# A change to a kernel

A Trainium2 kernel in Tile for eight cores. Each change is traced through the code before it is run; then its result is given, and at the end why.

## The inputs

From the reference program:

~~~python
kernel_name = 'mk_decoder_postln_d1_seqx_r4_b66292'
~~~

The reference program's inputs, by name, type and shape, before any split over the cores:

~~~text
x: bfloat16 [8, 512, 256]
ctx_1024: bfloat16 [8, 512, 256]
mask_Bx16xSxS2_ff0: bfloat16 [8, 16, 512, 512]
L0_attn_Wq_amp: bfloat16 [256, 256]
L0_attn_Wk_amp: bfloat16 [256, 256]
L0_attn_Wq_phi: bfloat16 [256, 256]
L0_attn_Wk_phi: bfloat16 [256, 256]
L0_attn_Wv: bfloat16 [256, 256]
L0_attn_Wo: bfloat16 [256, 256]
L0_attn_score_log_scale: bfloat16 [16]
L0_xattn_W_q: bfloat16 [256, 512]
L0_xattn_W_k: bfloat16 [256, 512]
L0_xattn_W_v: bfloat16 [256, 256]
L0_xattn_W_o: bfloat16 [256, 256]
L0_xattn_lambda_q1: bfloat16 [16, 16]
L0_xattn_lambda_k1: bfloat16 [16, 16]
L0_xattn_lambda_q2: bfloat16 [16, 16]
L0_xattn_lambda_k2: bfloat16 [16, 16]
L0_xattn_rms_scale: bfloat16 [16]
L0_ffn_w_router: bfloat16 [256]
L0_ffn_w_block: bfloat16 [256, 256]
~~~

## The kernel

This version passes the check below. Parts that the changes do not touch are left out, as marked.

~~~python
import contextlib
from collections import deque
import concourse.bass as bass
import concourse.tile as tile
from concourse import mybir
F32 = mybir.dt.float32
BF = mybir.dt.bfloat16
I32 = mybir.dt.int32
ACT = mybir.ActivationFunctionType
ALU = mybir.AluOpType
AX = mybir.AxisListType
ET = mybir.EngineType
PI = 3.1415925
# ... lines 14 to 16 left out
        "x": (b, None, None),
        "ctx_1024": (b, None, None),
        "mask_Bx16xSxS2_ff0": (b, None, None, None),
    }
def bc(ap, n):
    return ap.unsqueeze(len(ap.shape)).broadcast_to(list(ap.shape) + [n])
def kernel(tc, ins, outs):
    nc = tc.nc
    out = outs[0]
    T, V, S, G, D = nc.tensor, nc.vector, nc.scalar, nc.gpsimd, nc.sync
    QB = [(0, 96), (96, 96), (192, 64)]
    with contextlib.ExitStack() as stack:
# ... lines 29 to 35 stand in the diff
        def const(shape, dt, name, tag=None):
            return cp.tile(shape, dt, name=name, tag=tag or name)
        def load_w(key, eng, cols):
            t = const([128, 2, cols], BF, "w_" + key)
            eng.dma_start(out=t[:], in_=ins[key].rearrange("(b p) d -> p b d", p=128))
            return t
        x_sb = const([128, 4, 256], BF, "x_sb")
        lsl = const([128, 16], BF, "lsl")
        S.dma_start(out=lsl[:], in_=ins["L0_attn_score_log_scale"][:].partition_broadcast(128))
        D.dma_start(out=x_sb[:], in_=ins["x"][0].rearrange("(t p) d -> p t d", p=128))
        w_qa = load_w("L0_attn_Wq_amp", S, 256)
        w_ka = load_w("L0_attn_Wk_amp", D, 256)
        w_qp = load_w("L0_attn_Wq_phi", S, 256)
        w_kp = load_w("L0_attn_Wk_phi", D, 256)
        S.preload_act_table_set("exp_and_others")
        w_v = load_w("L0_attn_Wv", D, 256)
        ctx_sb = const([128, 4, 256], BF, "ctx_sb")
        D.dma_start(out=ctx_sb[:], in_=ins["ctx_1024"][0].rearrange("(t p) d -> p t d", p=128))
        xw_k = load_w("L0_xattn_W_k", D, 512)
        w_o = load_w("L0_attn_Wo", D, 256)
        xw_v = load_w("L0_xattn_W_v", D, 256)
        xw_q = load_w("L0_xattn_W_q", D, 512)
        lams = const([128, 4, 256], BF, "lams")
        for i, key in enumerate(("lambda_q1", "lambda_k1", "lambda_q2", "lambda_k2")):
            D.dma_start(out=lams[:, i, :], in_=ins["L0_xattn_" + key][:, :].flatten().partition_broadcast(128))
        rms = const([128, 16], BF, "rms")
        D.dma_start(out=rms[:], in_=ins["L0_xattn_rms_scale"][:].partition_broadcast(128))
        xw_o = load_w("L0_xattn_W_o", D, 256)
# ... lines 64 to 73 stand in the diff
        S.activation(esl[:], lsl[:], ACT.Exp)
        tri = const([128, 128], BF, "tri")
        G.memset(tri[:], 1.0)
        G.affine_select(out=tri[:], in_=tri[:], compare_op=ALU.is_ge, fill=0.0, base=0,
                        pattern=[[1, 128]], channel_multiplier=-1)
        identf = const([128, 128], F32, "identf")
        G.tensor_copy(identf[:], ident[:])
        vaug = const([128, 4, 16, 17], BF, "vaug")
        xv = const([128, 4, 2, 16, 17], BF, "xv")
        V.memset(vaug[:, :, :, 16:17], 1.0)
        V.memset(xv[:, :, :, :, 16:17], 1.0)
        onesf = const([128, 128], F32, "onesf")
        V.memset(onesf[:], 1.0)
        onesb = const([128, 1], BF, "onesb")
        V.memset(onesb[:], 1.0)
# ... lines 89 to 95 stand in the diff
                for b in range(2):
# ... lines 97 to 103 stand in the diff
            for i in range(2):
                for b in range(2):
                    T.transpose(pt[:, i, b * 128:(b + 1) * 128], src[:, tp * 2 + b, i * 128:(i + 1) * 128], ident[:])
            (S.copy if ev == "a" else V.tensor_copy)(dst[:, :, tp * 256:(tp + 1) * 256], pt[:])
        def proj(j0, tp):
            p = ps.tile([128, 2, 512], F32, name="pj", tag="sc")
            for t2 in range(2):
                tb = tp * 2 + t2
                for ib in range(2):
# ... lines 113 to 126 stand in the diff
        rq = const([128, 4, 32], F32, "rq")
        def rsqrt_dve(y, v, n, shape=None):
            nv = wp.tile([128, n], F32, name="nw_v")
            t = wp.tile([128, n], F32, name="nw_t")
            V.tensor_scalar(nv[:], v, -0.5, None, op0=ALU.mult)
            V.tensor_single_scalar(t[:].bitcast(I32), v.bitcast(I32), 1, op=ALU.logical_shift_right)
            V.tensor_scalar(y.bitcast(I32), t[:].bitcast(I32), -1, 0x5F3759DF, op0=ALU.mult, op1=ALU.add)
            for _ in range(3):
                V.tensor_tensor(t[:], y, y, op=ALU.mult)
                V.tensor_tensor(t[:], t[:], nv[:], op=ALU.mult)
                V.scalar_tensor_tensor(y, t[:], 1.5, y, op0=ALU.add, op1=ALU.mult)
        def norm_sq(tp, eng):
            sl = slice(tp * 2, tp * 2 + 2)
            af = amp[:, sl, :].rearrange("p t f -> p (t f)")
            eng.tensor_tensor(sq[:, sl].rearrange("p t h d -> p (t h d)"), af, af, op=ALU.mult)
            eng.tensor_tensor(sq8[:, sl], sq[:, sl, :, 0:8], sq[:, sl, :, 8:16], op=ALU.add)
        def norm_rs(tp):
            sl = slice(tp * 2, tp * 2 + 2)
            v = wp.tile([128, 64], F32, name="nrm_v")
            V.tensor_reduce(out=ss[:, sl, :], in_=sq8[:, sl], axis=AX.X, op=ALU.add)
            V.tensor_scalar(v[:], ss[:, sl, :].rearrange("p t h -> p (t h)"), 1.0 / 16, 1e-6, op0=ALU.mult, op1=ALU.add)
            rsqrt_dve(rq[:, sl, :].rearrange("p t h -> p (t h)"), v[:], 64)
            V.scalar_tensor_tensor(rq[:, sl, 0:16], rq[:, sl, 0:16], 0.25,
                                   esl[:].unsqueeze(1).broadcast_to([128, 2, 16]), op0=ALU.mult, op1=ALU.mult)
        def norm_an(tp, eng):
            sl = slice(tp * 2, tp * 2 + 2)
            eng.tensor_tensor(an[:, sl].rearrange("p t (h d) -> p (t h) d", d=16),
                              amp[:, sl, :].rearrange("p t (h d) -> p (t h) d", d=16),
                              bc(rq[:, sl, :].rearrange("p t h -> p (t h)"), 16), op=ALU.mult)
        def prod(tp, s, src):
            sl = slice(tp * 2, tp * 2 + 2)
            V.tensor_tensor(qk[:, sl, :, s, :].rearrange("p t h d -> p (t h) d"),
                            an[:, sl, :].rearrange("p t (h d) -> p (t h) d", d=16),
                            src[:, sl, :].rearrange("p t (h d) -> p (t h) d", d=16), op=ALU.mult)
        def qk_tr(tp, cg):
            pt = ps.tile([128, 2, 2, 2, 128], BF, name="ptqk", tag="ms")
            for a in range(2):
                for b in range(2):
                    c = a * 4 + cg * 2 + b
                    for t in range(2):
# ... lines 167 to 172 stand in the diff
        def vproj(tb):
            p = ps.tile([128, 256], F32, name="pv", tag="ms")
# ... lines 175 to 180 stand in the diff
        transpose_w(wT[:, :, 3, :], w_ka, "v")
        pa0 = proj(2, 0)
        transpose_x(xT, x_sb, 1)
        pa1 = proj(2, 1)
        S.activation(amp[:, 0:2, :], pa0[:], ACT.Softplus)
        transpose_w(wT[:, :, 0, :], w_qp, "v")
        transpose_w(wT[:, :, 1, :], w_kp, "v")
        S.activation(amp[:, 2:4, :], pa1[:], ACT.Softplus)
# ... lines 189 to 238 stand in the diff
            G.tensor_tensor(dst, tmp[:, 0:n], mhalf[:, 0:n], op=ALU.pow)
        ov = {}
        cur = {}
        def self_units(hf):
            res = []
            o = wp.tile([128, 2, 256], BF, name="oself")
            ov["s", hf] = o
            step = 2 if hf == 0 else 1
            for g in range(2):
                for h0 in range(g * 8, g * 8 + 8, step):
                    res.append(self_unit(hf, g, h0, h0 == g * 8, h0 + step == g * 8 + 8, o))
            return res
        def self_unit(hf, g, h0, first, last, o):
            st = {}
            def scores():
                sp = st["sp"] = ps.tile([128, 2, 512], F32, name="sps", tag="sc")
                if hf == 0:
                    for kb, off in ((0, 0), (1, 256)):
# ... lines 257 to 284 stand in the diff
                pr = st["pr"]
                if first:
                    cur["av"] = ps.tile([128, 2, 8, 17], F32, name="avs", tag="av")
                a = cur["av"]
                fl = [first]
                def mm(outp, l, r, stop):
                    T.matmul(outp, l, r, start=fl[0], stop=stop, skip_group_check=True)
                    fl[0] = False
                if hf == 0:
                    for i in range(2):
                        for qb, kb, o_ in ((0, 0, 0), (1, 0, 128), (1, 1, 256)):
                            mm(a[:, qb, h0 + i - g * 8, :], pr[:, i, o_:o_ + 128], vaug[:, kb, h0 + i, :], qb == kb)
                else:
                    for qb, kb, o_ in ((0, 0, 0), (0, 1, 256), (0, 2, 512), (1, 0, 128), (1, 1, 384), (1, 2, 640), (1, 3, 768)):
                        mm(a[:, qb, h0 - g * 8, :], pr[:, o_:o_ + 128], vaug[:, kb, h0, :], kb == qb + 2)
                if last:
                    rr = rself[:, hf, g]
                    V.reciprocal(rr, a[:, :, :, 16])
                    V.tensor_tensor(o[:, :, g * 128:(g + 1) * 128].rearrange("p q (h d) -> p q h d", d=16),
# ... lines 304 to 310 stand in the diff
            def f1():
                pt = ps.tile([128, 2, 2, 128], BF, name="pt3", tag="ms")
                for ib in range(2):
                    for qb in range(2):
                        T.transpose(pt[:, ib, qb, :], o[:, qb, ib * 128:(ib + 1) * 128], ident[:])
                oT = st["oT"] = wp.tile([128, 2, 256], BF, name="oT")
                V.tensor_copy(oT[:], pt[:].rearrange("p a b c -> p a (b c)"))
            def f2():
                p = st["p"] = ps.tile([128, 2, 256], F32, name="po", tag="ms")
                first = True
                for qb in range(2):
                    T.matmul(p[:, qb, :], ident[:], x_sb[:, hf * 2 + qb, :], start=first, stop=False, skip_group_check=True)
                    first = False
                    for ib in range(2):
                        T.matmul(p[:, qb, :], st["oT"][:, ib, qb * 128:(qb + 1) * 128], woT[:, ib, :], start=False,
# ... lines 326 to 333 left out
            def f3():
                for i in range(2):
                    V.tensor_scalar(x1[:, hf * 2 + i, :], st["p"][:, i, :], st["mv"][:, i, 0:1], st["rs"][:, i:i + 1],
                                    op0=ALU.subtract, op1=ALU.mult)
                V.tensor_copy(x1b[:, sl, :], x1[:, sl, :])
            def f4():
                pt = ps.tile([128, 2, 2, 128], BF, name="pt4", tag="ms")
                for ib in range(2):
                    for qb in range(2):
                        T.transpose(pt[:, ib, qb, :], x1b[:, hf * 2 + qb, ib * 128:(ib + 1) * 128], ident[:])
                x1T = st["x1T"] = wp.tile([128, 2, 256], BF, name="x1T")
                V.tensor_copy(x1T[:], pt[:].rearrange("p a b c -> p a (b c)"))
                st["qz"] = wp.tile([128, 4, 256], BF, name="qz")
            def f5(cc):
                def f():
                    p = ps.tile([128, 2, 256], F32, name="pq", tag="ms")
                    for i in range(2):
                        c = cc * 2 + i
                        for ib in range(2):
                            T.matmul(p[:, i, :], xw_q[:, ib, c * 128:(c + 1) * 128], st["x1T"][:, ib, :], start=(ib == 0), stop=(ib == 1))
                    V.tensor_scalar(st["qz"][:, cc * 2:cc * 2 + 2, :], p[:], 0.25, None, op0=ALU.mult)
                return f
# ... lines 356 to 371 stand in the diff
        mload = deque((hf, h) for hf in range(2) for h in heads)
        def load_mask():
            if not mload:
                return
            hf, h = mload.popleft()
            t = mp.tile([128, 3, 512], BF, name="mst")
            mst[hf, h] = t
            v = msrc[0, h, hf * 256:(hf + 1) * 256, :]
            D.dma_start(out=t[0:96, 0:2, :], in_=v[0:192, :].rearrange("(b p) k -> p b k", p=96))
            D.dma_start(out=t[0:96, 2, :], in_=v[160:256, :])
            c, j = divmod(h, 4)
            D.dma_start(out=t[96:128, :, :], in_=kT[32 * j:32 * j + 32, c, :].unsqueeze(1).broadcast_to([32, 3, 512]))
        def x_units(hf):
            o = wp.tile([128, 2, 256], BF, name="ox")
            ov["x", hf] = o
            return [x_unit(hf, cp2, j, kb, o) for cp2 in range(2) for j in range(4) for kb in range(4)]
        def x_unit(hf, cp2, j, kb, o):
            st = {}
            def scores():
                sp = st["sp"] = ps.tile([128, 2, 2, 256], F32, name="spx", tag="sc")
                for i in range(2):
                    c = cp2 * 2 + i
                    for b, (off, n) in enumerate(QB):
# ... lines 395 to 400 stand in the diff
                pr = st["pr"] = pp.tile([128, 2, 2, 256], BF, name="prX", tag="pr")
                S.activation(pr[:], st["sp"][:], ACT.Exp)
            def av():
                pr = st["pr"]
                if kb == 0:
                    cur["avx"] = ps.tile([128, 2, 2, 2, 17], F32, name="avx", tag="av")
                a = cur["avx"]
                first = kb == 0
                for i in range(2):
                    c = cp2 * 2 + i
                    for s in range(2):
                        for qb in range(2):
                            T.matmul(a[:, qb, i, s, :], pr[:, i, s, qb * 128:(qb + 1) * 128], xv[:, kb, s, 4 * c + j, :],
                                     start=first, stop=(kb == 3), skip_group_check=True)
                            first = False
                if kb == 3:
                    x_norm(a)
            def x_norm(a):
                rr = rx[:, hf, cp2, j]
# ... lines 420 to 423 left out
                d = wp.tile([128, 4, 16], F32, name="dx")
# ... lines 425 to 427 left out
                V.tensor_tensor(dsq[:], d[:], d[:], op=ALU.mult)
                s4 = wp.tile([128, 4], F32, name="s4")
                V.tensor_reduce(out=s4[:], in_=dsq[:], axis=AX.X, op=ALU.add)
                r4 = wp.tile([128, 4], F32, name="r4")
                pow_half(r4[:], s4[:], 1.0 / 16, 4)
                def fin():
                    V.tensor_tensor(o[:].rearrange("p q (c j d) -> p q c j d", c=4, j=4)[:, :, cp2 * 2:cp2 * 2 + 2, j, :],
                                    d[:].rearrange("p (q h) d -> p q h d", q=2), bc(r4[:].rearrange("p (q h) -> p q h", q=2), 16), op=ALU.mult)
                    if j == 3:
                        fx = fin_x[hf]
                        if cp2 == 0:
# ... lines 439 to 446 stand in the diff
        def x_finish(hf):
            sl = slice(hf * 2, hf * 2 + 2)
            st = {}
            def tr(ib):
                pt = ps.tile([128, 2, 128], BF, name="pt5", tag="ms")
                for qb in range(2):
                    T.transpose(pt[:, qb, :], ov["x", hf][:, qb, ib * 128:(ib + 1) * 128], ident[:])
                V.tensor_copy(st["oT"][:, ib, :], pt[:].rearrange("p a b -> p (a b)"))
            def half0():
                st["oT"] = wp.tile([128, 2, 256], BF, name="oT")
                tr(0)
            def g1():
                tr(1)
            def g2():
                oT = st["oT"]
                p = st["p"] = ps.tile([128, 2, 256], F32, name="po", tag="ms")
                pT = st["pT"] = ps.tile([128, 2, 256], F32, name="poT", tag="ms")
                first = True
                for qb in range(2):
                    for src in (x1b, x1lo):
                        T.matmul(p[:, qb, :], ident[:], src[:, hf * 2 + qb, :], start=first, stop=False, skip_group_check=True)
                        first = False
                first = True
                for eb in range(2):
                    for qb in range(2):
                        T.matmul(pT[:, eb, qb * 128:(qb + 1) * 128], x1b[:, hf * 2 + qb, eb * 128:(eb + 1) * 128], ident[:],
                                 start=first, stop=False, skip_group_check=True)
                        first = False
                for ib in range(2):
                    for qb in range(2):
                        T.matmul(p[:, qb, :], oT[:, ib, qb * 128:(qb + 1) * 128], xwo[:, ib, :], start=False, stop=(ib == 1), skip_group_check=True)
                for ib in range(2):
                    for eb in range(2):
                        T.matmul(pT[:, eb, :], xwo[:, ib, eb * 128:(eb + 1) * 128], oT[:, ib, :], start=False, stop=(ib == 1), skip_group_check=True)
                s6 = wp.tile([128, 2, 6], F32, name="lnst")
                mv = st["mv"] = wp.tile([128, 2, 2], F32, name="lnmv")
                rs = st["rs"] = wp.tile([128, 2], F32, name="lnrs")
                for i in range(2):
                    V.bn_stats(s6[:, i, :], p[:, i, :])
                    V.bn_aggr(mv[:, i, :], s6[:, i, :])
                pow_half(rs[:], mv[:, :, 1], 1.0, 2)
                raw = st["raw"] = wp.tile([128, 2], F32, name="raw")
# ... lines 489 to 495 stand in the diff
                raw = st["raw"]
                V.scalar_tensor_tensor(raw[:], mv[:, :, 0], nswr[:], raw[:], op0=ALU.mult, op1=ALU.add)
                V.tensor_tensor(sc[:, sl], raw[:], rs[:], op=ALU.mult)
                dg = wp.tile([128, 2, 128], F32, name="dg", bufs=1)
                for i in range(2):
                    V.tensor_scalar(dg[:, i, :], identf[:], sc[:, hf * 2 + i:hf * 2 + i + 1], None, op0=ALU.mult)
                st["dg"] = dg
                for i in range(2):
                    V.tensor_scalar(x2[:, hf * 2 + i, :], p[:, i, :], mv[:, i, 0:1], rs[:, i:i + 1], op0=ALU.subtract, op1=ALU.mult)
            def g4():
                pb = st["pb"] = ps.tile([128, 256], F32, name="pb", tag="ms")
                for i in range(2):
                    T.matmul(pb[:, i * 128:(i + 1) * 128], onesf[:], st["dg"][:, i, :], start=True, stop=True)
                ph = ps.tile([128, 2, 256], F32, name="ph", tag="ms")
                for qb in range(2):
                    for ib in range(2):
                        T.matmul(ph[:, qb, :], st["xrT"][:, ib, qb * 128:(qb + 1) * 128], wbc[:, ib, :], start=(ib == 0), stop=(ib == 1))
                if hf == 0:
                    h = st["h"] = const([128, 2, 256], F32, "h0")
                    for i in range(2):
                        V.tensor_scalar(h[:, i, :], ph[:, i, :], st["rs"][:, i:i + 1], None, op0=ALU.mult)
                else:
                    st["ph"] = ph
                t2 = wp.tile([128, 2], F32, name="t2")
                r2 = wp.tile([128, 2], F32, name="r2")
                G.tensor_tensor(t2[:], st["rs"][:], st["rs"][:], op=ALU.mult)
                G.tensor_tensor(t2[:], t2[:], st["mv"][:, :, 1], op=ALU.mult)
                pow_half(r2[:], t2[:], 4.0, 2)
                for i in range(2):
                    G.tensor_scalar(yb[:, hf * 2 + i, :], x2[:, hf * 2 + i, :], 2.0, r2[:, i:i + 1], op0=ALU.mult, op1=ALU.mult)
# ... lines 526 to 537 stand in the diff
                    for i in range(2):
                        S.activation(g[:, i, :], st["ph"][:, i, :], ACT.Gelu_apprx_tanh, scale=st["rs"][:, i:i + 1])
            def ln3():
                g = st["g"]
                z = wp.tile([128, 2, 256], F32, name="z", tag="z")
                s6 = wp.tile([128, 2, 6], F32, name="lnst")
                mv = wp.tile([128, 2, 2], F32, name="lnmv")
                rs = wp.tile([128, 2], F32, name="lnrs")
                nb = wp.tile([128, 2], F32, name="lnnb")
                (G if hf == 0 else V).tensor_tensor(z[:], g[:], x2[:, sl, :], op=ALU.add)
                for i in range(2):
                    V.bn_stats(s6[:, i, :], z[:, i, :])
                    V.bn_aggr(mv[:, i, :], s6[:, i, :])
# ... lines 551 to 561 stand in the diff
            return lambda: transpose_x(ctxT, ctx_sb, tp)
        def k_proj(c):
            def f():
                p = ps.tile([128, 512], F32, name="pk", tag="ms")
                for ib in range(2):
                    T.matmul(p[:], xw_k[:, ib, c * 128:(c + 1) * 128], ctxT[:, ib, :], start=(ib == 0), stop=(ib == 1))
                V.tensor_copy(kT[:, c, :], p[:])
            return f
        def xv_proj(tb):
            def f():
                p = ps.tile([128, 256], F32, name="pxv", tag="ms")
                for ib in range(2):
                    T.matmul(p[:], ctxT[:, ib, tb * 128:(tb + 1) * 128], xw_v[:, ib, :], start=(ib == 0), stop=(ib == 1))
                V.tensor_copy(xv[:, tb, 0, :, 0:16], p[:].rearrange("p (h d) -> p h d", d=16))
                G.tensor_tensor(xv[:, tb, 1, :, 0:16], xv[:, tb, 0, :, 0:16], bc(nlam[:], 16), op=ALU.mult)
            return f
        def lam():
            lp = wp.tile([128, 2, 256], F32, name="lp", tag="z")
            l2 = wp.tile([128, 2, 16], F32, name="l2")
            lv = lams[:].rearrange("p (a b) c -> p a b c", b=2)
            G.tensor_tensor(lp[:], lv[:, :, 0, :], lv[:, :, 1, :], op=ALU.mult)
            V.tensor_reduce(out=l2[:], in_=lp[:].rearrange("p a (h d) -> p a h d", d=16), axis=AX.X, op=ALU.add)
            S.activation(l2[:], l2[:], ACT.Exp)
            V.tensor_tensor(nlam[:], l2[:, 1, :], l2[:, 0, :], op=ALU.subtract)
            V.tensor_scalar(nlam[:], nlam[:], -0.8, None, op0=ALU.add)
        def wo_scale():
            rrow = wp.tile([128, 128], F32, name="rrow", bufs=1)
            G.tensor_tensor(rrow[:].rearrange("p (a d) -> p a d", d=16), rms[:].unsqueeze(1).broadcast_to([128, 8, 16]),
                            identf[:].rearrange("p (a d) -> p a d", d=16), op=ALU.mult)
            rcol = wp.tile([128, 1], F32, name="rcol")
            V.tensor_reduce(out=rcol[:], in_=rrow[:], axis=AX.X, op=ALU.add)
            V.tensor_scalar(xwo[:], xw_o[:], rcol[:], 0.2, op0=ALU.mult, op1=ALU.mult)
        def wb_center():
            pm = ps.tile([128, 256], F32, name="pm", tag="ms")
            for ib in range(2):
                T.matmul(pm[:], ones256[:], w_b[:, ib, :], start=(ib == 0), stop=(ib == 1))
            for ib in range(2):
                V.tensor_tensor(wbc[:, ib, :], w_b[:, ib, :], pm[:], op=ALU.subtract)
            V.tensor_reduce(out=nswr[:], in_=wr[:], axis=AX.X, op=ALU.add)
            V.tensor_scalar(nswr[:], nswr[:], -1.0, None, op0=ALU.mult)
# ... lines 602 to 650 stand in the diff
        g1, g2, g3, g4 = f1["steps"]
        f0["gelu"]()
        g1()
        g2()
        g3()
        g4()
        f1["gelu"]()
        f0["ln3"]()
        pb = f1["st"]["pb"]
        rAB = wp.tile([128, 2], F32, name="rAB")
        rBB = wp.tile([128, 2], F32, name="rBB")
        cab = cp.tile([128, 2, 256], BF, name="cab")
        for i in range(2):
            V.tensor_scalar(cab[:, i, :], pb[:], sc[:, i:i + 1], None, op0=ALU.is_gt)
            V.tensor_reduce(out=rAB[:, i:i + 1], in_=cab[:, i, :], axis=AX.X, op=ALU.add)
        pc = ps.tile([128, 2], F32, name="pc", tag="av")
        for b in range(2):
            for i in range(2):
                T.matmul(pc[:, b:b + 1], cab[:, i, b * 128:(b + 1) * 128], onesb[:], start=(b == 0 and i == 0), stop=(i == 1), skip_group_check=True)
        f1["own"](rBB)
        f1["ln3"]()
        sel = cp.tile([128, 4], F32, name="sel")
        V.tensor_tensor(rAB[:], rAB[:], rAA[:], op=ALU.add)
        V.tensor_scalar(sel[:, 0:2], rAB[:], 383.5, None, op0=ALU.is_lt)
        V.scalar_tensor_tensor(sel[:, 2:4], rBB[:], 127.5, pc[:], op0=ALU.subtract, op1=ALU.is_lt)
        y = cp.tile([128, 4, 256], BF, name="y")
# ... lines 677 to 683 stand in the diff
            cc.wait_inc(recv, 16, acquire=[every[:]])
        for r in range(8):
            eng = nc.sync if r % 2 == 0 else nc.scalar
            eng.dma_start(out=out[r].rearrange("(t p) d -> p t d", p=128), in_=every[:, r, :].rearrange("p (t d) -> p t d", t=4))
~~~

## The check

Each version is built for the chip and then run in the instruction-level simulator with its race detector on. The run must end, and the outputs must be finite and agree with the reference within bounds. A version can fail by a data race, a semaphore race, a deadlock, NaN or inf, wrong values, a read of memory that it has not written, or a refusal by the build. The simulator fills memory that was never written with NaN and refuses most reads of bytes that still belong to an earlier tile. Tile gives a tile its slot at its first write; tiles of one tag take their slots in the order in which the code first writes them, while other ready work may be reordered; a deadlock over slots is found when the kernel is built. The race detector takes semaphore waits and drains, with what follows from them, as order. Queue order serves between TensorE's matmuls and transposes, except in the row-tile case below; on another engine it does not order a compute instruction's write after an earlier compute instruction's read, whatever the distance. It also counts as data races, when nothing orders them, two engines on one PSUM bank and 32-partition quadrant, reads included; two matmuls from different row tiles of one tiling mode into one bank and quadrant; and two Pool instructions in which different Q7 cores both read or both write the same 16 partitions, the cores being counted from each operand's start partition. A wait on an engine's compute instruction covers its earlier compute instructions. Most reads of SBUF or PSUM bytes last written under another tensor's name are refused, padding included.

## Change 1, to the kernel above

~~~diff
--- before.py
+++ after.py
@@ -29,7 +29,7 @@
         cp = stack.enter_context(tc.sbuf_pool(name="const", bufs=1))
         wp = stack.enter_context(tc.sbuf_pool(name="work", bufs=2))
         pp = stack.enter_context(tc.sbuf_pool(name="pp", bufs=6))
-        mp = stack.enter_context(tc.sbuf_pool(name="mp", bufs=11))
+        mp = stack.enter_context(tc.sbuf_pool(name="mp", bufs=8))
         ps = stack.enter_context(tc.psum_pool(name="ps", bufs=2))
         order = contextlib.ExitStack()
         order.enter_context(tc.manual_schedule(engines={ET.PE, ET.Activation, ET.DVE, ET.Pool, ET.SP}))
@@ -64,10 +64,14 @@
         wr = const([128, 256], BF, "wr")
         D.dma_start(out=wr[:], in_=ins["L0_ffn_w_router"][:].partition_broadcast(128))
         w_b = load_w("L0_ffn_w_block", D, 256)
+        qp = const([128, 4, 4, 512], BF, "qp")
+        warm = const([128, 512], BF, "warm")
+        V.memset(warm[:], 0.0)
         ident = const([128, 128], BF, "ident")
         G.memset(ident[:], 0.0)
         G.affine_select(out=ident[:], in_=ident[:], compare_op=ALU.not_equal, fill=1.0, base=0,
                         pattern=[[-1, 128]], channel_multiplier=1)
+        V.memset(qp[:].rearrange("p a b c -> p (a b c)"), 0.0)
         halfpi = const([128, 1], F32, "halfpi")
         V.memset(halfpi[:], PI / 2)
         esl = const([128, 16], F32, "esl")
@@ -89,7 +93,6 @@
         mhalf = const([128, 16], F32, "mhalf")
         V.memset(mhalf[:], -0.5)
         mov = [const([128, 4, 2, 256], BF, f"mov{j}") for j in range(4)]
-        tie = const([128, 2, 256], F32, "tie")
         def transpose_w(dst, w, ev):
             pt = ps.tile([128, 2, 256], BF, name="ptw", tag="ms")
             for i in range(2):
@@ -97,7 +100,7 @@
                     T.transpose(pt[:, i, b * 128:(b + 1) * 128], w[:, b, i * 128:(i + 1) * 128], ident[:])
             (S.copy if ev == "a" else V.tensor_copy)(dst, pt[:])
         xT = const([128, 2, 512], BF, "xT")
-        wT = const([128, 2, 4, 256], BF, "wT", tag="te")
+        wT = const([128, 2, 4, 256], BF, "wT")
         wvT = const([128, 2, 256], BF, "wvT")
         def transpose_x(dst, src, tp, ev="v"):
             pt = ps.tile([128, 2, 256], BF, name="ptx", tag="ms")
@@ -113,14 +116,13 @@
                     T.matmul(p[:, t2, :], xT[:, ib, tb * 128:(tb + 1) * 128],
                              wT[:, ib, j0:j0 + 2, :].rearrange("p a b -> p (a b)"), start=(ib == 0), stop=(ib == 1))
             return p
-        ph2 = cp.tile([128, 2, 4, 512], F32, name="ph2", tag="big")
+        ph2 = cp.tile([128, 2, 4, 512], F32, name="ph2", tag="p1")
         tph, aph = ph2[:, 0], ph2[:, 1]
-        sn = const([128, 4, 512], BF, "sn", tag="tb")
-        cs = const([128, 4, 512], BF, "cs", tag="tc")
+        pb16 = cp.tile([128, 4, 4, 512], BF, name="pb16", tag="p2")
+        sn, cs, an = pb16[:, 0], pb16[:, 1], pb16[:, 2]
+        sq = pb16[:, 3].rearrange("p t (h d) -> p t h d", d=16)
         amp = const([128, 4, 512], BF, "amp")
-        sq = const([128, 4, 32, 16], BF, "sq", tag="ta")
         sq8 = const([128, 4, 32, 8], BF, "sq8")
-        an = const([128, 4, 512], BF, "an", tag="td")
         qk = const([128, 4, 32, 2, 16], BF, "qk")
         qkT = const([128, 8, 512], BF, "qkT")
         ss = const([128, 4, 32], F32, "ss")
@@ -167,6 +169,9 @@
                         T.transpose(pt[:, a, b, t, :], qk[:, tp * 2 + t, c * 4:c * 4 + 4].rearrange("p h s d -> p (h s d)"), ident[:])
             V.tensor_copy(qkT[:].rearrange("p (a c) t -> p a c t", a=2)[:, :, cg * 2:cg * 2 + 2, tp * 256:(tp + 1) * 256],
                           pt[:].rearrange("p a b t q -> p a b (t q)"))
+            for j in range(4):
+                r = slice(32 * j, 32 * j + 32)
+                V.tensor_copy(qp[r, j, cg * 2:cg * 2 + 2, tp * 256:(tp + 1) * 256], qkT[r, cg * 2:cg * 2 + 2, tp * 256:(tp + 1) * 256])
         def absphi(tp):
             sl = slice(tp * 2, tp * 2 + 2)
             V.tensor_single_scalar(aph[:, sl, :].bitcast(I32), tph[:, sl, :].bitcast(I32), 0x7FFFFFFF, op=ALU.bitwise_and)
@@ -175,6 +180,11 @@
             for ib in range(2):
                 T.matmul(p[:], xT[:, ib, tb * 128:(tb + 1) * 128], wvT[:, ib, :], start=(ib == 0), stop=(ib == 1))
             V.tensor_copy(vaug[:, tb, :, 0:16], p[:].rearrange("p (h d) -> p h d", d=16))
+        def spin(n):
+            pw = ps.tile([128, 512], F32, name="pw", tag="av")
+            for _ in range(n):
+                T.matmul(pw[:], warm[:, 0:128], warm[:], start=True, stop=True)
+        spin(8)
         transpose_x(xT, x_sb, 0)
         transpose_w(wT[:, :, 2, :], w_qa, "a")
         S.preload_act_table_set("softplus")
@@ -189,50 +199,46 @@
         S.preload_act_table_set("silu_and_others")
         norm_sq(0, V)
         norm_sq(1, G)
-        for j in range(4):
-            m = mov[j]
-            G.memset(m[96:128].rearrange("p a b c -> p (a b c)"), 0.0)
-            mi = m[0:96].rearrange("p a b c -> p (a b) c")
-            G.tensor_copy(mi[:, :, 0:96], ident[0:96, 0:96].unsqueeze(1).broadcast_to([96, 8, 96]))
-            G.tensor_copy(mi[:, :, 96:192], ident[0:96, 0:96].unsqueeze(1).broadcast_to([96, 8, 96]))
-            G.tensor_copy(mi[:, :, 192:256], ident[0:96, 32:96].unsqueeze(1).broadcast_to([96, 8, 64]))
         pp0 = proj(0, 0)
         pp1 = proj(0, 1)
         norm_rs(0)
         S.activation(tph[:, 0:2, :], pp0[:], ACT.Tanh)
+        S.activation(tph[:, 2:4, :], pp1[:], ACT.Tanh)
+        S.activation(sn[:, 0:2, :], tph[:, 0:2, :], ACT.Sin, scale=PI)
         absphi(0)
+        S.activation(cs[:, 0:2, :], aph[:, 0:2, :], ACT.Sin, scale=-PI, bias=halfpi[:])
+        S.activation(sn[:, 2:4, :], tph[:, 2:4, :], ACT.Sin, scale=PI)
         norm_an(0, V)
-        transpose_w(wvT[:], w_v, "v")
-        S.activation(sn[:, 0:2, :], tph[:, 0:2, :], ACT.Sin, scale=PI)
-        S.activation(cs[:, 0:2, :], aph[:, 0:2, :], ACT.Sin, scale=-PI, bias=halfpi[:])
-        vproj(0)
-        vproj(1)
-        S.activation(tph[:, 2:4, :], pp1[:], ACT.Tanh)
+        absphi(1)
+        S.activation(cs[:, 2:4, :], aph[:, 2:4, :], ACT.Sin, scale=-PI, bias=halfpi[:])
         prod(0, 1, sn)
         prod(0, 0, cs)
-        absphi(1)
-        S.activation(sn[:, 2:4, :], tph[:, 2:4, :], ACT.Sin, scale=PI)
-        S.activation(cs[:, 2:4, :], aph[:, 2:4, :], ACT.Sin, scale=-PI, bias=halfpi[:])
+        transpose_w(wvT[:], w_v, "v")
         S.preload_act_table_set("exp_and_others")
         qk_tr(0, 0)
+        vproj(0)
         qk_tr(0, 1)
+        vproj(1)
+        norm_rs(1)
+        norm_an(1, G)
         rself = const([128, 2, 2, 2, 8], F32, "rself")
         rx = const([128, 2, 2, 4, 8], F32, "rx")
-        x1 = const([128, 4, 256], F32, "x1", tag="td")
+        xf = cp.tile([128, 4, 4, 256], F32, name="xf", tag="p1")
+        x1, x2, yb, dy = xf[:, 0], xf[:, 1], xf[:, 2], xf[:, 3]
         x1b = const([128, 4, 256], BF, "x1b")
-        x1lo = const([128, 4, 256], BF, "x1lo", tag="te")
-        x2 = const([128, 4, 256], F32, "x2", tag="tc")
-        yb = const([128, 4, 256], F32, "yb", tag="ta")
-        dy = const([128, 4, 256], F32, "dy", tag="tb")
+        x1lo = const([128, 4, 256], BF, "x1lo")
         sc = const([128, 4], F32, "sc")
         ctxT = const([128, 2, 512], BF, "ctxT")
         kT = const([128, 4, 512], BF, "kT")
-        woT = const([128, 2, 256], BF, "woT")
-        xwo = const([128, 2, 256], BF, "xwo")
+        woT = const([128, 2, 256], BF, "woT", tag="w_L0_attn_Wq_amp")
+        xwo = const([128, 2, 256], BF, "xwo", tag="w_L0_attn_Wk_amp")
         nlam = const([128, 16], F32, "nlam")
         nswr = const([128, 1], F32, "nswr")
-        wbc = const([128, 2, 256], BF, "wbc")
+        wbc = const([128, 2, 256], BF, "wbc", tag="w_L0_attn_Wq_phi")
         bg = deque()
+        pend = deque()
+        posts = deque()
+        slot = [0]
         def pow_half(dst, src, scale, n):
             tmp = wp.tile([128, 16], F32, name="rst")
             G.tensor_scalar(tmp[:, 0:n], src, scale, 1e-5, op0=ALU.mult, op1=ALU.add)
@@ -257,28 +263,30 @@
                         n = 256 - 128 * kb
                         for i in range(2):
                             c, j = divmod(h0 + i, 4)
-                            r = slice(32 * j, 32 * j + 32)
-                            T.matmul(sp[:, i, off:off + n], qkT[r, 4 + c, kb * 128:(kb + 1) * 128],
-                                     qkT[r, c, kb * 128:256], start=True, stop=True, tile_position=(32 * j, 0))
+                            T.matmul(sp[:, i, off:off + n], qkT[:, 4 + c, kb * 128:(kb + 1) * 128],
+                                     qp[:, j, c, kb * 128:256], start=True, stop=True)
                 else:
                     c, j = divmod(h0, 4)
-                    r = slice(32 * j, 32 * j + 32)
                     spf = sp[:].rearrange("p a b -> p (a b)")
                     for kb in range(4):
                         off = (0, 256, 512, 768)[kb]
                         n = 128 if kb == 3 else 256
-                        T.matmul(spf[:, off:off + n], qkT[r, 4 + c, kb * 128:(kb + 1) * 128],
-                                 qkT[r, c, 512 - n:512], start=True, stop=True, tile_position=(32 * j, 0))
+                        T.matmul(spf[:, off:off + n], qkT[:, 4 + c, kb * 128:(kb + 1) * 128],
+                                 qp[:, j, c, 512 - n:512], start=True, stop=True)
             def exp():
                 sp = st["sp"]
                 if hf == 0:
                     pr = st["pr"] = pp.tile([128, 2, 384], BF, name="prA", tag="pr")
                     S.activation(pr[:], sp[:, :, 0:384], ACT.Exp)
+                else:
+                    pr = st["pr"] = pp.tile([128, 896], BF, name="prB", tag="pr")
+                    S.activation(pr[:], sp[:].rearrange("p a b -> p (a b)")[:, 0:896], ACT.Exp)
+            def post():
+                pr = st["pr"]
+                if hf == 0:
                     dv = pr[:].rearrange("p i (b q) -> p i b q", q=128)[:, :, 0::2, :]
                     V.tensor_tensor(dv, dv, tri[:].unsqueeze(1).unsqueeze(1).broadcast_to([128, 2, 2, 128]), op=ALU.mult)
                 else:
-                    pr = st["pr"] = pp.tile([128, 896], BF, name="prB", tag="pr")
-                    S.activation(pr[:], sp[:].rearrange("p a b -> p (a b)")[:, 0:896], ACT.Exp)
                     dv = pr[:].rearrange("p (b q) -> p b q", q=128)[:, 4:7:2, :]
                     G.tensor_tensor(dv, dv, tri[:].unsqueeze(1).broadcast_to([128, 2, 128]), op=ALU.mult)
             def av():
@@ -304,7 +312,7 @@
                                     a[:, :, :, 0:16], bc(rr, 16), op=ALU.mult)
                     if g == 1:
                         bg.extend(self_finish(hf, o))
-            return scores, exp, av, 3
+            return scores, exp, post, av, 3
         def self_finish(hf, o):
             sl = slice(hf * 2, hf * 2 + 2)
             st = {}
@@ -356,16 +364,16 @@
             def f6():
                 ov["q", hf] = st["qz"]
                 if hf == 0:
-                    load_mov(0)
+                    for j in range(4):
+                        load_mov(0, j)
                 for t in range(hf * 2, hf * 2 + 2):
                     G.tensor_tensor(x1lo[:, t, :], x1[:, t, :], x1b[:, t, :], op=ALU.subtract)
-            return [f1, f2, f3, f4, f5(0), f5(1), f6]
-        def load_mov(hf):
+            return [f1, None, f2, None, None, f3, None, None, f4, None, f5(0), f5(1), f6]
+        def load_mov(hf, j):
             qz = ov["q", hf]
-            for j in range(4):
-                for s in range(2):
-                    r = 32 * j + 16 * s
-                    D.dma_start(out=mov[j][96 + 16 * s:112 + 16 * s, :, s, :], in_=qz[r:r + 16, :, :])
+            for s in range(2):
+                r = 32 * j + 16 * s
+                D.dma_start(out=mov[j][96 + 16 * s:112 + 16 * s, :, s, :], in_=qz[r:r + 16, :, :])
         msrc = ins["mask_Bx16xSxS2_ff0"]
         mst = {}
         heads = [4 * (2 * cp2 + i) + j for cp2 in range(2) for j in range(4) for i in range(2)]
@@ -395,6 +403,8 @@
                         T.matmul(sp[:, i, :, off:off + n], mst[hf, 4 * c + j][:, b, kb * 128:(kb + 1) * 128],
                                  mov[j][:, c, :, off:off + n], start=True, stop=True)
                 if kb == 3:
+                    if hf == 0 and cp2 == 1:
+                        load_mov(1, j)
                     load_mask()
                     load_mask()
             def exp():
@@ -439,8 +449,8 @@
                             bg.append(fx["half0"])
                         else:
                             bg.extend(fx["rest"])
-                bg.append(fin)
-            return scores, exp, av, 2
+                posts.append((slot[0], fin))
+            return scores, exp, None, av, 2
         ra = const([128, 4], F32, "ra")
         rb = const([128, 4], F32, "rb")
         rAA = const([128, 2], F32, "rAA")
@@ -489,7 +499,7 @@
                 for i in range(2):
                     scr = wp.tile([128, 256], F32, name="scr", bufs=1)
                     V.scalar_tensor_tensor(scr[:], p[:, i, :], 1.0, wr[:], op0=ALU.mult, op1=ALU.mult, accum_out=raw[:, i:i + 1])
-                xrT = st["xrT"] = wp.tile([128, 2, 256], BF, name="xrT")
+                xrT = st["xrT"] = wp.tile([128, 2, 256], BF, name="xrT", bufs=1)
                 (S.copy if hf == 1 else V.tensor_copy)(xrT[:], pT[:])
             def g3():
                 p, mv, rs = st["p"], st["mv"], st["rs"]
@@ -526,12 +536,12 @@
             def own(rk):
                 for i in range(2):
                     cmp = wp.tile([128, 256], F32, name="cmp", bufs=1)
-                    V.scalar_tensor_tensor(cmp[:], st["pb"][:], sc[:, hf * 2 + i:hf * 2 + i + 1], tie[:, i, :], op0=ALU.subtract,
+                    V.scalar_tensor_tensor(cmp[:], st["pb"][:], sc[:, hf * 2 + i:hf * 2 + i + 1], cur["tie"][:, i, :], op0=ALU.subtract,
                                            op1=ALU.is_gt, accum_out=rk[:, i:i + 1])
             def g5():
                 own(rAA)
             def gelu():
-                g = st["g"] = wp.tile([128, 2, 256], F32, name="gl")
+                g = st["g"] = wp.tile([128, 2, 256], F32, name="gl", bufs=1)
                 if hf == 0:
                     S.activation(g[:], st["h"][:], ACT.Gelu_apprx_tanh)
                 else:
@@ -551,11 +561,11 @@
                 pow_half(rs[:], mv[:, :, 1], 1.0, 2)
                 G.tensor_tensor(nb[:], mv[:, :, 0], rs[:], op=ALU.mult)
                 G.tensor_scalar(nb[:], nb[:], -1.0, None, op0=ALU.mult)
-                ya = wp.tile([128, 2, 256], F32, name="ya")
+                ya = wp.tile([128, 2, 256], F32, name="ya", bufs=1)
                 for i in range(2):
                     S.activation(ya[:, i, :], z[:, i, :], ACT.Identity, scale=rs[:, i:i + 1], bias=nb[:, i:i + 1])
                 G.tensor_tensor(dy[:, sl, :], ya[:], yb[:, sl, :], op=ALU.subtract)
-            return dict(half0=half0, rest=[g1, g2, g3, g4, g5] if hf == 0 else [], steps=(g1, g2, g3, g4), st=st, own=own,
+            return dict(half0=half0, rest=[g1, None, g2, None, None, g3, None, None, g4, g5] if hf == 0 else [], steps=(g1, g2, g3, g4), st=st, own=own,
                         gelu=gelu, ln3=ln3)
         fin_x = [x_finish(0), x_finish(1)]
         def ctx_t(tp):
@@ -602,49 +612,65 @@
         ones256 = const([128, 128], BF, "ones256")
         G.memset(ones256[:], 1.0 / 256)
         def mk_tie():
+            tie = cur["tie"] = const([128, 2, 256], F32, "tie", tag="lams")
             G.memset(tie[:], 0.0)
             for t in range(2):
                 G.affine_select(out=tie[:, t, :], in_=tie[:, t, :], compare_op=ALU.is_ge, fill=-1e-37, base=-128 * t,
                                 pattern=[[1, 256]], channel_multiplier=-1)
+        def mk_mov():
+            m = mov[0]
+            V.memset(m[96:128].rearrange("p a b c -> p (a b c)"), 0.0)
+            mi = m[0:96].rearrange("p a b c -> p (a b) c")
+            V.tensor_copy(mi[:, :, 0:96], ident[0:96, 0:96].unsqueeze(1).broadcast_to([96, 8, 96]))
+            V.tensor_copy(mi[:, :, 96:192], ident[0:96, 0:96].unsqueeze(1).broadcast_to([96, 8, 96]))
+            V.tensor_copy(mi[:, :, 192:256], ident[0:96, 32:96].unsqueeze(1).broadcast_to([96, 8, 64]))
+            for j in range(1, 4):
+                D.dma_start(out=mov[j][:].rearrange("p a b c -> p (a b c)"), in_=m[:].rearrange("p a b c -> p (a b c)"))
         bg.extend([
-            lambda: norm_rs(1), lambda: norm_an(1, G), lambda: vproj(2), lambda: vproj(3),
-            lambda: (prod(1, 1, sn), prod(1, 0, cs)), lambda: qk_tr(1, 0), lambda: qk_tr(1, 1),
-            ctx_t(0), ctx_t(1), lam, k_proj(0), k_proj(1), lambda: [load_mask() for _ in range(4)],
-            lambda: transpose_w(woT[:], w_o, "v"), k_proj(2), k_proj(3), lambda: [load_mask() for _ in range(7)],
-            wo_scale, xv_proj(0), xv_proj(1), xv_proj(2), xv_proj(3),
+            lambda: vproj(2), lambda: vproj(3), None,
+            lambda: (prod(1, 1, sn), prod(1, 0, cs)), None, lambda: qk_tr(1, 0), lambda: qk_tr(1, 1),
+            ctx_t(0), ctx_t(1), lambda: transpose_w(woT[:], w_o, "v"), k_proj(0), k_proj(1),
+            lambda: [load_mask() for _ in range(4)], mk_mov, k_proj(2), k_proj(3), lambda: [load_mask() for _ in range(4)],
+            lam, wo_scale, xv_proj(0), xv_proj(1), xv_proj(2), xv_proj(3),
         ])
         late_bg = [wb_center, mk_tie]
-        pend = deque()
-        slot = [0]
         def run(units, rate):
             for u in units:
-                scores, exp, av, lag = u
+                scores, exp, post, av, lag = u
                 scores()
                 exp()
+                if post is not None:
+                    posts.append((slot[0], post))
                 pend.append((slot[0], av, lag))
-                while pend and slot[0] - pend[0][0] >= pend[0][2]:
-                    pend.popleft()[1]()
-                for _ in range(rate):
-                    if bg:
-                        bg.popleft()()
-                slot[0] += 1
+                advance(rate)
+        def advance(rate):
+            while posts and slot[0] - posts[0][0] >= 2:
+                posts.popleft()[1]()
+            while pend and slot[0] - pend[0][0] >= pend[0][2]:
+                pend.popleft()[1]()
+            for _ in range(rate):
+                step()
+            slot[0] += 1
+        def step():
+            if bg:
+                f = bg.popleft()
+                if f is not None:
+                    f()
         def flush_bg():
             while bg:
-                bg.popleft()()
+                step()
         run(self_units(0), 1)
         run(self_units(1), 2)
         if ("q", 0) not in ov:
             flush_bg()
         assert ("q", 0) in ov
         xa = x_units(0)
-        run(xa[:2], 1)
+        run(xa[:8], 1)
         bg.extend(late_bg)
-        run(xa[2:], 1)
-        flush_bg()
-        load_mov(1)
+        run(xa[8:], 1)
         run(x_units(1), 1)
-        while pend:
-            pend.popleft()[1]()
+        while pend or posts:
+            advance(1)
         S.preload_act_table_set("gelu_apprx_tanh_and_others")
         flush_bg()
         f0, f1 = fin_x
@@ -677,7 +703,7 @@
         for t in range(4):
             V.scalar_tensor_tensor(y[:, t, :], dy[:, t, :], sel[:, t:t + 1], yb[:, t, :], op0=ALU.mult, op1=ALU.add)
         order.close()
-        every = cp.tile([128, 8, 1024], BF, name="every", tag="big")
+        every = cp.tile([128, 8, 1024], BF, name="every", tag="p2")
         with tc.collective(replica_groups=[list(range(8))], shared_outs=[every[:]], sems=1) as cc:
             (recv,) = cc.sems
             cc.remote_dma_broadcast_einops(every[:], y[:].rearrange("p t d -> p (t d)"), remote_sem=recv, repeat="R p f -> S p R f")
~~~

### Trace

1. Hunks in order.
   - `mp` goes from 11 to 8 bufs.
   - New `qp` (16384 B per partition) and `warm` (1024 B), with memsets on VectorE.
   - `tie` moves into tag `lams`. `wT` leaves tag `te`.
   - `ph2` takes tag `p1`. `sn, cs, an, sq` become views of `pb16` (tag `p2`). `x1, x2, yb, dy` become views of `xf` (tag `p1`). `every` takes tag `p2`.
   - `woT`, `xwo`, `wbc` take the tags of `w_qa`, `w_ka`, `w_qp`.
   - `qk_tr` fills `qp`. `spin(8)` uses PSUM tag `av`. The start-up order changes.
   - Self scores use full-height matmuls. `post` is split from `exp`. `load_mov` takes a `j`, and its second half moves into `scores`.
   - `fin` goes through `posts`. `xrT`, `gl`, `ya` get `bufs=1`.
   - `mk_mov`, the `bg` list and `run/advance/step` are new.

2. Space, in bytes per partition.
   - Added: `qp` 16384, `warm` 1024, `x1lo` split from `wT` 2048.
   - Removed: three masks 3×3072 = 9216, `tie` 2048, three weights 3072, `xrT` 1024, `gl` 2048, `ya` 2048.
   - The old tags `ta..td` (4×4096) and `big` (16384) equal `p2` plus `p1`.
   - Net: 19456 − 19456 = 0. The new total equals one that fitted.

3. Are the self scores still the same numbers? The stationary is `qkT[:, 4 + c, ...]` with all 128 rows, so the four heads' keys are stacked. The moving operand `qp[:, j, c, ...]` is zero except on rows 32j to 32j+31, by `V.memset(qp..., 0.0)` and then `V.tensor_copy(qp[r, j, ...], qkT[r, ...])`. The other heads' rows multiply zeros, and `qkT` is finite there because each `qk_tr` writes all partitions. Both operands start at partition 0, and no row tiles remain. Token halves: `qk_tr(0, *)` precedes the first self unit, and the second half is timed in step 5.

4. Views and shared tags.
   - `xf` is first written in `f3`. The last reads of `tph`/`aph` are `absphi` and the Sin activations before the self units.
   - `every` follows `pb16`, whose last readers are the `prod(1, ...)` calls.
   - `woT`, `xwo`, `wbc` follow weights read only by the early `transpose_w` calls. The tag strings match `"w_" + key`.
   - `tie` is 2×256×4 = 2048 B, equal to `lams`. `mk_tie` is queued behind `lam` in a FIFO.
   - `own` reads `cur["tie"]` only in `g5` or later, so the key exists.

5. Trips of `run`. The `bg` list has 23 entries. Slots 0 to 7 take entries 1 to 8, so `qk_tr(1, 0)` and `qk_tr(1, 1)` (entries 6 and 7) run at slots 5 and 6, before the `hf` 1 scores at slot 8. `prod(1, ...)` is entry 4, and `norm_an(1, G)` came earlier. The last `hf` 0 `av` runs at slot 10 and appends 13 entries, for 36 in all. At rate 2, entry 36 (`f6`) runs at slot 21. Cross scores start at slot 24, so the assert holds and `load_mov(0, j)` is issued in time.

6. Can `load_mov(1, j)` meet a missing `ov["q", 1]`? The last self unit is slot 23 and its `av` runs at slot 26. The 13 entries then run at slots 26 to 38, with `late_bg` queued behind them. The first `hf == 0 and cp2 == 1` unit with `kb == 3` is cross unit 19, at slot 43. The key is set five slots earlier. Its DMA overwrites `mov[j]` after the last `hf` 0 matmul on that `j` in code order, and Tile adds the wait. The question closes.

7. Masks with 8 slots: four plus four are loaded, exactly the `cp2` 0 pairs, whose `kT` chunks 0 and 1 precede them. Each `kb == 3` loads two after the last reads of its two. Live tiles never exceed 8, and pair k arrives at pair k−4.

8. `mk_mov` writes rows 0:96, columns 0:256, and rows 96:128 of `mov[0]`, then copies it whole to the other three. Every byte is written before `load_mov` or a matmul. VectorE replaces Pool on partitions 96 to 127, so no new Pool core overlap arises there.

9. `post` runs at slot s+2 and `av` at s+3, and `advance` serves `posts` first. At an `exp`, at most four `pr` tiles are live, against 6. `fin` runs two slots after `x_norm`, which recurs every four, so the two `dx` and `r4` slots suffice. The tail loop `while pend or posts` increments the slot each time and ends.

10. PSUM: `sc` takes 4 banks, `ms` 2 and `av` 2. `pw` is one bank of `av`, released after its eight matmuls. `warm` is set first. Matmuls complete in program order, as the Trainium skill's tensor-engine page states, so the overwrites of `pw` are harmless. `po` stays live across the `None` steps, but only `bg` entries use `ms` there and `bg` is FIFO, so two slots suffice. In `g2`, `po` and `poT` fill both slots. `poT` is drained in `g2` and `po` in `g3`, before `g4` writes `pb` and `ph`.

11. `gl` with one slot: the code calls `f0["gelu"]()`, later `f1["gelu"]()`, and only then `f0["ln3"]()`, which reads the first `gl`. Does this close a cycle? The second Gelu on ScalarE needs the first `gl` released by `(G if hf == 0 else V).tensor_tensor(z[:], g[:], ...)` on Pool. That Pool instruction needs `f0`'s Gelu, `x2` of half 0 and a `z` slot (two exist, and `lp` is long finished). Ahead of it on Pool are the `g4` operations of half 1, fed by VectorE. The `xrT` copy on ScalarE precedes the second Gelu. Nothing before the Pool read waits on that Gelu. With per-engine order ScalarE waits and Pool advances, so there is no cycle. Only a builder imposing one global order over all engines would be stuck.

12. `ya` and `xrT` with one slot: `ya` of half 0 is read by `G.tensor_tensor(dy...)` before `f1["ln3"]` writes the next. `xrT` of half 0 is read in `g4` at about slot 67, well before `f1`'s `g2`.

13. Start-up order: the Tanh and Sin calls all precede `preload_act_table_set("exp_and_others")`. `pp0` and `pp1` use the two `sc` slots freed by the Softplus reads. `transpose_w(wvT[:], w_v, "v")` precedes `vproj(0)`. `absphi(1)` follows its Tanh.

14. Weighing: the riskiest new access is the second write of single-slot `gl`, closed by the Pool read in `f0["ln3"]`, which depends on nothing behind that write. Next is `load_mov(1, j)`, closed by slot 38 against slot 43. No certain fault remains. The forecast is a pass, with a slot deadlock as the main residual risk.

Verdict before the run: it passes the check (chance of passing: 80 in 100).

### Result

The version passed the check.

## Why change 1 passed

A near version deadlocked:

~~~text
concourse.bass_interp.DeadlockException: Deadlock detected!
Tile dx_1261 (needed by I-1262, InstTensorTensor from kernel.py::434) is waiting for a slot of tag 'dx' (without tag= or offset=, a tile's tag is its name) of pool 'work' (bufs=2); all of that tag's slots are held by dx_1064, dx_1157.
If the tiles on a line above must be live at the same time, raise bufs= for their tag or give some of them another tag.
Core 0, ins I-1264, InstTensorTensor from kernel.py::436 deadlocked waiting for instruction I-1262, InstTensorTensor from kernel.py::434 to complete in instruction I-1264
[cut]
~~~

From that version to this one:

~~~diff
--- before.py
+++ after.py
@@ -94,5 +94,4 @@
         V.memset(mhalf[:], -0.5)
         mov = [const([128, 4, 2, 256], BF, f"mov{j}") for j in range(4)]
-        tie = const([128, 2, 256], F32, "tie", tag="lams")
         def transpose_w(dst, w, ev):
             pt = ps.tile([128, 2, 256], BF, name="ptw", tag="ms")
@@ -238,4 +237,7 @@
         wbc = const([128, 2, 256], BF, "wbc", tag="w_L0_attn_Wq_phi")
         bg = deque()
+        pend = deque()
+        posts = deque()
+        slot = [0]
         def pow_half(dst, src, scale, n):
             tmp = wp.tile([128, 16], F32, name="rst")
@@ -448,5 +450,5 @@
                         else:
                             bg.extend(fx["rest"])
-                bg.append(fin)
+                posts.append((slot[0], fin))
             return scores, exp, None, av, 2
         ra = const([128, 4], F32, "ra")
@@ -535,5 +537,5 @@
                 for i in range(2):
                     cmp = wp.tile([128, 256], F32, name="cmp", bufs=1)
-                    V.scalar_tensor_tensor(cmp[:], st["pb"][:], sc[:, hf * 2 + i:hf * 2 + i + 1], tie[:, i, :], op0=ALU.subtract,
+                    V.scalar_tensor_tensor(cmp[:], st["pb"][:], sc[:, hf * 2 + i:hf * 2 + i + 1], cur["tie"][:, i, :], op0=ALU.subtract,
                                            op1=ALU.is_gt, accum_out=rk[:, i:i + 1])
             def g5():
@@ -611,4 +613,5 @@
         G.memset(ones256[:], 1.0 / 256)
         def mk_tie():
+            tie = cur["tie"] = const([128, 2, 256], F32, "tie", tag="lams")
             G.memset(tie[:], 0.0)
             for t in range(2):
@@ -632,7 +635,4 @@
         ])
         late_bg = [wb_center, mk_tie]
-        pend = deque()
-        posts = deque()
-        slot = [0]
         def run(units, rate):
             for u in units:
@@ -670,5 +670,5 @@
         run(xa[8:], 1)
         run(x_units(1), 1)
-        while pend:
+        while pend or posts:
             advance(1)
         S.preload_act_table_set("gelu_apprx_tanh_and_others")
~~~

The easiest place to break was the `dx` tag: pool `work` has bufs=2, and each `d` is held until `fin` reads it. What keeps it right is `posts.append((slot[0], fin))`, served by `while posts and slot[0] - posts[0][0] >= 2`. `x_norm` runs at slots 29, 33 and 37, and `fin` at 31, 35 and 39, so one `dx` is finished before the next is written.

The near version had `bg.append(fin)`. At slot 26 the last self `av` puts 13 entries, six of them `None`, into `bg`. At rate 1 they fill slots 26 to 38, and the first `fin`, appended at 29, would run at 39. The third `x_norm` comes at 37, before any `fin`. That matches the message: I-1262 waits for a `dx` slot, with both held by dx_1064 and dx_1157. The writer's line is left out, but I-1264, which waits for it, is by its line number `V.tensor_tensor(dsq[:], d[:], d[:], op=ALU.mult)`. That product and `fin` are both on VectorE, whose order `tc.manual_schedule` appears to keep as written, so the release sits behind the wait. The rule, two slots per tag, comes from the code and the message.

The kernel before the change also had `bg.append(fin)`. There the self-finish list held seven entries and two `late_bg` entries stood ahead, so the first `fin` ran at 35, before 37. `while pend or posts` drains the last `fin`.

On a chip. No chip run of this version is shown, and a pass in the simulator leaves that open.

The trace in hindsight. The forecast was right. Step 9 decided it: "`fin` runs two slots after `x_norm`, which recurs every four, so the two `dx` and `r4` slots suffice", which is exactly the place where the near version deadlocked. Recounts agree: 19456 bytes on both sides, 23 + 13 = 36 entries, `f6` at slot 21, slot 38 against 43, and `g4` at slot 67. Step 14 nevertheless ranked `gl` and `load_mov(1, j)` as the riskiest places, not `dx`. The pass settles step 11's doubt about a global order over single-slot `gl`. The first writes of `dx` are in left-out lines, but the printed read in `fin` was enough for step 9.

To carry over. When a change pads a rate-limited FIFO of deferred work, recount when each deferred last reader runs against the write that needs its slot, as with `fin` and the two `dx` slots here.
